# A change to a kernel

A Trainium2 kernel in Tile. Each change is traced through the code before it is run; then its result is given, and at the end why.

## The inputs

From the reference program:

~~~python
kernel_name = 'mk_adaln_attn_ffn_d1_seqx_r8_0d0b8c'
~~~

The reference program's inputs, by name, type and shape:

~~~text
x: float32 [64, 32, 512]
itok_B_0_15: int32 [64]
condB_codebook: float32 [64]
L0_cond_weights: float32 [16, 32, 32]
L0_attn_Wq: float32 [512, 4096]
L0_attn_bq: float32 [4096]
L0_attn_Wk: float32 [512, 4096]
L0_attn_bk: float32 [4096]
L0_attn_Wv: float32 [512, 4096]
L0_attn_bv: float32 [4096]
L0_attn_Wo: float32 [4096, 512]
L0_attn_bo: float32 [512]
L0_attn_gq: float32 [4096]
L0_attn_gk: float32 [4096]
L0_cond2_weight: float32 [512, 512]
L0_cond2_scale_log: float32 [512, 4, 1]
L0_cond2_lora_A: float32 [64, 512]
L0_cond2_lora_B: float32 [512, 64]
L0_ffn_A: float32 [8, 16, 512]
L0_ffn_B: float32 [8, 512, 16]
L0_ffn_Wr: float32 [8, 512]
L0_ffn_br: float32 [8]
~~~

## The kernel

This version passes the check below. Lines that stand in the diff are not repeated here, as marked.

~~~python
# ... lines 1 to 4 stand in the diff
from concourse.masks import make_identity
from concourse._compat import with_exitstack
F32 = mybir.dt.float32
FR = mybir.dt.float32r
I32 = mybir.dt.int32
AF = mybir.ActivationFunctionType
ALU = mybir.AluOpType
AX = mybir.AxisListType
P = 128
NB, C, T = 64, 32, 512
NTOK = NB * C
HD = 128
NH = 32
INNER = NH * HD
# ... lines 19 to 28 stand in the diff
    cp = ctx.enter_context(tc.tile_pool(name="const", bufs=1))
    big = ctx.enter_context(tc.tile_pool(name="big", bufs=1))
# ... lines 31 to 83 stand in the diff
        nc.vector.reciprocal(mx, mx)
        nc.vector.tensor_scalar(cb, cb, mx, None, ALU.mult)
        th = cp.tile([P, 63], F32, name="th")
        nc.vector.tensor_tensor(th, cb[:, 0:63], cb[:, 1:64], ALU.add)
        nc.vector.tensor_scalar(th, th, 0.5, None, ALU.mult)
        lo = cp.tile([P, 2, 64], F32, name="leaf_lo")
        hi = cp.tile([P, 2, 64], F32, name="leaf_hi")
        nc.vector.memset(lo[:, 0, 0:1], -BIG)
        nc.vector.memset(hi[:, 0, 0:1], BIG)
        n, cur = 1, 0
        while n < 64:
            span = 64 // n
            t = th[:, span // 2 - 1 :: span]
            l0, h0 = lo[:, cur, 0:n], hi[:, cur, 0:n]
            l1 = lo[:, 1 - cur, 0 : 2 * n].rearrange("p (n two) -> p two n", two=2)
            h1 = hi[:, 1 - cur, 0 : 2 * n].rearrange("p (n two) -> p two n", two=2)
            nc.vector.tensor_copy(l1[:, 0, :], l0)
            nc.vector.tensor_tensor(l1[:, 1, :], l0, t, ALU.max)
            nc.vector.tensor_tensor(h1[:, 0, :], h0, t, ALU.min)
# ... lines 103 to 389 stand in the diff
    ar = np.concatenate([a["L0_ffn_A"].reshape(128, T), a["L0_ffn_Wr"]], axis=0)
    arrays = {
        "x": a["x"],
# ... lines 393 to 404 stand in the diff
        "bt": a["L0_ffn_B"].transpose(0, 2, 1).reshape(128, T),
        "br": a["L0_ffn_br"],
    }
    nc = bacc.Bacc("TRN2", target_bir_lowering=False, num_devices=1)
    feed, args = {}, []
    for name, v in arrays.items():
        v = np.ascontiguousarray(v)
        feed[f"in_{name}"] = v
        args.append(nc.dram_tensor(f"in_{name}", v.shape, mybir.dt.from_np(v.dtype), kind="ExternalInput").ap())
    args.append(nc.dram_tensor("out_0", _OUT[0], mybir.dt.from_np(np.dtype(_OUT[1])), kind="ExternalOutput").ap())
    with tile.TileContext(nc) as tc:
        adaln_attn_ffn(tc, *args)
    r = run_bass_kernel_spmd(nc, [feed], core_ids=[0])
    return r.results[0]["out_0"]
~~~

## The check

Each version is built for the chip and then run in the instruction-level simulator with its race detector on. The run must end, and the outputs must be finite and agree with the reference within bounds. A version can fail by a data race, a semaphore race, a deadlock, NaN or inf, wrong values, a read of memory that it has not written, or a refusal by the build. The simulator fills memory that was never written with NaN and refuses most reads of bytes that still belong to an earlier tile. Tile gives a tile its slot at its first write; tiles of one tag take their slots in the order in which the code first writes them, while other ready work may be reordered; a deadlock over slots is found when the kernel is built.

## Change 1, to the kernel above

~~~diff
--- before.py
+++ after.py
@@ -1,4 +1,4 @@
-from contextlib import ExitStack
+import math
 import concourse.bass as bass
 import concourse.tile as tile
 from concourse import mybir
@@ -19,10 +19,13 @@
 NHALF = 2
 TH = NTOK // NHALF
 GH = TH // P
+NG = NTOK // P
 NBLK = TH // 512
 KC = T // P
 EPS = 1e-6
 BIG = 3.0e38
+W2K = 20
+WHL = 8
 @with_exitstack
 def adaln_attn_ffn(ctx, tc, x, itok, cbk, wcond, wqk, wvo, vecs, bo, w2, slog, lat, lbt, ar, bt, br, out):
     nc = tc.nc
@@ -31,53 +34,243 @@
     wp = ctx.enter_context(tc.tile_pool(name="wp", bufs=1))
     sp = ctx.enter_context(tc.tile_pool(name="small", bufs=1))
     pp = ctx.enter_context(tc.tile_pool(name="pp", bufs=1, space=bass.MemoryType.PSUM))
+    dp = ctx.enter_context(tc.tile_pool(name="dram", bufs=1, space=bass.MemoryType.DRAM))
     def psum(name):
-        return pp.tile([P, 512], F32, tag="mm", bufs=5, name=name)
+        return pp.tile([P, 512], F32, tag="mm", bufs=6, name=name)
     def psum2(name):
-        return pp.tile([P, 512], F32, tag="sp", bufs=3, name=name)
+        return pp.tile([P, 512], F32, tag="sp", bufs=2, name=name)
     def w2k(name, dt=F32):
-        return sp.tile([P, 512], dt, tag="w2k", bufs=11, name=name)
+        return sp.tile([P, 512], dt, tag="w2k", bufs=W2K, name=name)
+    def arena(i, dt, name):
+        return big.tile([P, 2, 512], dt, tag=f"u{i}", name=name)
+    def bcast(v, n, name, pool=cp):
+        t = pool.tile([P, n], v.dtype, name=name)
+        nc.scalar.dma_start(t, v.rearrange("(o n) -> o n", o=1).to_broadcast([P, n]))
+        return t
+    xf = x.rearrange("b c t -> (b c) t")
+    of = out.rearrange("b c t -> (b c) t")
     idx_f = cp.tile([P, NB], I32, name="idx_f")
     nc.sync.dma_start(idx_f, itok.rearrange("(o n) -> o n", o=1).to_broadcast([P, NB]))
     lane = cp.tile([P, 1], I32, name="lane")
     for j in range(4):
         nc.gpsimd.iota(lane[32 * j : 32 * j + 32, :], pattern=[[0, 1]], base=0, channel_multiplier=1)
-    idx = cp.tile([P, NTOK // P], I32, name="idx")
+    idx = cp.tile([P, NG], I32, name="idx")
     for j in range(4):
         q = slice(32 * j, 32 * j + 32)
         nc.vector.tensor_scalar(idx[q, :], idx_f.rearrange("p (g j) -> p j g", j=4)[q, j, :], float(C), None, ALU.mult)
-        nc.vector.tensor_tensor(idx[q, :], idx[q, :], lane[q, :].to_broadcast([32, NTOK // P]), ALU.add)
-    wc = cp.tile([P, NTOK // P, C], F32, name="wc")
-    for g in range(NTOK // P):
+        nc.vector.tensor_tensor(idx[q, :], idx[q, :], lane[q, :].to_broadcast([32, NG]), ALU.add)
+    wc = cp.tile([P, NG, C], F32, name="wc")
+    def gather(g):
         nc.gpsimd.indirect_dma_start(
             wc[:, g, :], None, wcond.rearrange("s c d -> (s c) d"),
             bass.IndirectOffsetOnAxis(ap=idx[:, g : g + 1], axis=0),
         )
-    vec = cp.tile([P, 5, NH], F32, name="vec")
-    nc.scalar.dma_start(vec, vecs)
-    bq, bk, bv = vec[:, 0, :], vec[:, 1, :], vec[:, 2, :]
-    gg = cp.tile([P, NH], F32, name="gg")
-    nc.vector.tensor_tensor(gg, vec[:, 3, :], vec[:, 4, :], ALU.mult)
-    ident = cp.tile([P, P], F32, name="ident")
-    make_identity(nc, ident)
-    ones = cp.tile([P, C], F32, name="ones")
-    nc.vector.memset(ones, 1.0)
-    bob = cp.tile([P, T], F32, name="bob")
-    nc.scalar.dma_start(bob, bo.rearrange("(o n) -> o n", o=1).to_broadcast([P, T]))
-    brb = cp.tile([P, 8], F32, name="brb")
-    nc.scalar.dma_start(brb, br.rearrange("(o n) -> o n", o=1).to_broadcast([P, 8]))
-    art = cp.tile([P, KC, 136], F32, name="art")
-    nc.scalar.dma_start(art, ar)
-    btt = cp.tile([P, T], F32, name="btt")
-    nc.scalar.dma_start(btt, bt)
-    bd = [cp.tile([P, 2, 4, P], F32, name=f"bd{i}") for i in range(2)]
-    for t in bd:
-        nc.gpsimd.memset(t, 0.0)
-    weff = big.tile([P, KC, T], F32, tag="weff", name="weff")
+    def split(dst_h, dst_l, src):
+        nc.scalar.copy(dst_h, src)
+        nc.vector.tensor_tensor(dst_l, src, dst_h.bitcast(F32), ALU.subtract)
+    def pair(tag, name):
+        return [big.tile([P, 2, 512], FR, tag=tag + e, name=name + e) for e in "hl"]
+    def hidden(hf, blk, A, f32s):
+        bdw = w2k(f"bdw{hf}_{blk}").rearrange("p (g t) -> p g t", g=4)
+        nc.vector.memset(bdw, 0.0)
+        xs = []
+        for g in range(4):
+            tg = hf * GH + 4 * blk + g
+            xt = w2k(f"x{tg}")
+            nc.sync.dma_start(xt, xf[tg * P : (tg + 1) * P, :])
+            xs.append(xt)
+        if hf == 0:
+            for g in range(4):
+                gather(4 * blk + g)
+        for g in range(4):
+            for j in range(4):
+                q = slice(32 * j, 32 * j + 32)
+                nc.vector.tensor_copy(bdw[q, g, q], wc[q, hf * GH + 4 * blk + g, :])
+        for k in range(2):
+            A[blk, k] = pair(f"a{blk}{k}", f"a{hf}_{blk}{k}")
+        for c in range(KC):
+            ps = psum(f"hid{hf}_{blk}_{c}")
+            for g in range(4):
+                nc.tensor.matmul(
+                    ps[:, g * P : (g + 1) * P], xs[g][:, c * P : (c + 1) * P], bdw[:, g, :], start=True, stop=True
+                )
+            f = w2k(f"hf{hf}_{blk}_{c}")
+            nc.scalar.copy(f, ps)
+            h, l = A[blk, c // 2]
+            split(h[:, c % 2, :], l[:, c % 2, :], f)
+            f32s[blk, c] = f
+    def combine(hf, A, f):
+        dst = {}
+        for i, s in enumerate(("s2", "s1", "s3", "s4")):
+            dst[s] = A[s] = [arena(2 * i + e, FR, f"{s}{hf}_{e}") for e in range(2)]
+        for k in range(2):
+            def t(name, a, b, op):
+                r = w2k(f"{name}{hf}_{k}")
+                nc.vector.tensor_tensor(r, a, b, op)
+                return r
+            s1 = t("s1", f[1, k], f[1, k + 2], ALU.add)
+            s2 = t("s2", s1, f[0, k], ALU.subtract)
+            split(dst["s2"][0][:, k, :], dst["s2"][1][:, k, :], s2)
+            split(dst["s1"][0][:, k, :], dst["s1"][1][:, k, :], s1)
+            s3 = t("s3", f[0, k], f[1, k], ALU.subtract)
+            split(dst["s3"][0][:, k, :], dst["s3"][1][:, k, :], s3)
+            s4 = t("s4", f[0, k + 2], s2, ALU.subtract)
+            split(dst["s4"][0][:, k, :], dst["s4"][1][:, k, :], s4)
+    def w_hi(name):
+        return wp.tile([P, 512], FR, tag="whi", bufs=WHL, name="h" + name)
+    def w_lo(name):
+        return wp.tile([P, 512], FR, tag="wlo", bufs=WHL, name="l" + name)
+    def w_raw(src, name):
+        raw = wp.tile([P, 7, 256], F32, tag="raw", bufs=2, name="r" + name)
+        nc.sync.dma_start(raw[:, 0:4, :], src.rearrange("p (s n) -> p s n", s=4))
+        return raw
+    def w_split(raw, sel, name):
+        n = len(range(7)[sel])
+        h, l = w_hi(name)[:, : n * 256], w_lo(name)[:, : n * 256]
+        split(h.rearrange("p (s n) -> p s n", s=n), l.rearrange("p (s n) -> p s n", s=n), raw[:, sel, :])
+        return h, l
+    def qk_weights(hf, p, i):
+        name = f"w{hf}_{p}_{i}"
+        r = w_raw(wqk[p, i], name)
+        b11, b12, b22, b21 = (r[:, s, :] for s in range(4))
+        nc.vector.tensor_tensor(r[:, 4, :], b22, b12, ALU.subtract)
+        nc.vector.tensor_tensor(b12, b12, b11, ALU.subtract)
+        nc.vector.tensor_tensor(r[:, 5, :], b22, b12, ALU.subtract)
+        nc.vector.tensor_tensor(r[:, 6, :], b21, r[:, 5, :], ALU.subtract)
+        res = {}
+        for k, (sel, prods) in enumerate((
+            (slice(0, 4, 3), (1, 2)), (slice(1, 6, 4), (5, 6)), (slice(2, 5, 2), (3, 7)), (slice(6, 7), (4,)),
+        )):
+            h, l = w_split(r, sel, f"{name}_{k}")
+            for e, prod in enumerate(prods):
+                res[prod] = (h[:, e * 256 : e * 256 + 256], l[:, e * 256 : e * 256 + 256])
+        return res
+    def mm3(ps, a, b, first, last):
+        (ah, al), (bh, bl) = a, b
+        nc.tensor.matmul(ps, al, bh, start=first, stop=False)
+        nc.tensor.matmul(ps, ah, bl, start=False, stop=False)
+        nc.tensor.matmul(ps, ah, bh, start=False, stop=last)
+    def phase_a(hf, A, first):
+        S = big.tile([P, NH // 2, 512], F32, tag="S", name=f"S{hf}")
+        sums = big.tile([P, 2, TH], F32, tag="sums", name=f"sums{hf}")
+        left = {1: A[0, 0], 2: A[0, 1], 3: A["s4"], 4: A[1, 1], 5: A["s1"], 6: A["s2"], 7: A["s3"]}
+        units = [(p, i) for p in range(NH // 2) for i in range(2)]
+        cur = first
+        prev, outs = {}, {}
+        for n, (p, i) in enumerate(units):
+            name = f"{hf}_{p}_{i}"
+            bias = (bq, bk)[i]
+            w = cur
+            def prod(k):
+                ps = psum(f"p{k}{name}")
+                for t in range(2):
+                    s = slice(t * P, t * P + P)
+                    mm3(ps, (w[k][0][:, s], w[k][1][:, s]), (left[k][0][:, t, :], left[k][1][:, t, :]), t == 0, t == 1)
+                return ps
+            def finish(e, blk, t, p=p, i=i, name=name):
+                h = 2 * p + e
+                acc = sums[:, i, blk * 512 : blk * 512 + 512]
+                if p == 0 and e == 0:
+                    nc.scalar.activation(acc, t, AF.Square)
+                else:
+                    sq = w2k(f"sq{name}_{e}_{blk}")
+                    nc.scalar.activation(sq, t, AF.Square)
+                    nc.gpsimd.tensor_tensor(acc, acc, sq, ALU.add)
+                if i == 1:
+                    nc.scalar.activation(t, t, AF.Copy, scale=gg[:, h : h + 1])
+                outs[i, e, blk] = t
+            def plus(u, ps, tag):
+                t = w2k(f"{tag}{name}")
+                nc.vector.tensor_tensor(t, u, ps, ALU.add)
+                return t
+            def result(u, ps, e, blk):
+                h = 2 * p + e
+                t = w2k(f"c{name}_{e}_{blk}")
+                nc.vector.scalar_tensor_tensor(t, ps, bias[:, h : h + 1], u, ALU.add, ALU.add)
+                finish(e, blk, t)
+            p1 = prod(1)
+            u1 = w2k(f"u1{name}")
+            nc.scalar.copy(u1, p1)
+            result(u1, prod(2), 0, 0)
+            u2 = plus(u1, prod(6), "u2")
+            if i == 0 and p > 0:
+                scores(hf, p - 1, prev, S)
+            p5 = prod(5)
+            u4 = plus(u2, p5, "u4")
+            if n + 1 < len(units):
+                cur = qk_weights(hf, *units[n + 1])
+            u3 = plus(u2, prod(7), "u3")
+            result(u3, p5, 1, 1)
+            result(u4, prod(3), 1, 0)
+            result(u3, prod(4), 0, 1)
+            if i == 1:
+                prev, outs = outs, {}
+        scores(hf, NH // 2 - 1, prev, S)
+        return S, sums
+    def scores(hf, p, outs, S):
+        ps = psum2(f"s{hf}_{p}")
+        for e in range(2):
+            for blk in range(NBLK):
+                q, k = outs[0, e, blk], outs[1, e, blk]
+                for b in range(16):
+                    j, col = b % 4, e * 256 + (4 * blk + b // 4) * 32
+                    nc.tensor.matmul(
+                        ps[32 * j : 32 * j + 32, col : col + 32], q[:, b * 32 : b * 32 + 32], k[:, b * 32 : b * 32 + 32],
+                        start=True, stop=True,
+                    )
+        nc.scalar.copy(S[:, p, :], ps)
+    def rms(hf, sums):
+        vps = psum2(f"var{hf}")
+        for g in range(GH):
+            nc.tensor.matmul(vps[:, 256 + 2 * g : 258 + 2 * g], sums[:, 0, g * P : (g + 1) * P], ones[:, 0:2], start=True, stop=True)
+        for b in range(TH // C):
+            j = b % 4
+            nc.tensor.matmul(
+                vps[32 * j : 32 * j + 32, (b // 4) * 32 : (b // 4) * 32 + 32], ones, sums[:, 1, b * 32 : b * 32 + 32],
+                start=True, stop=True,
+            )
+        n = 256 + 2 * GH
+        var, rs, t, F = (w2k(f"{s}{hf}")[:, :n] for s in ("var", "rs", "rst", "Fw"))
+        F = sp.tile([P, 256], F32, tag="F", bufs=1, name=f"F{hf}")
+        nc.vector.tensor_scalar(var, vps[:, :n], 1.0 / INNER, EPS, ALU.mult, ALU.add)
+        nc.scalar.activation(rs, var, AF.Sqrt)
+        nc.vector.reciprocal(rs, rs)
+        nc.vector.tensor_tensor(t, rs, rs, ALU.mult)
+        nc.vector.tensor_tensor(t, t, var, ALU.mult)
+        nc.vector.tensor_scalar(t, t, -0.5, 1.5, ALU.mult, ALU.add)
+        nc.vector.tensor_tensor(rs, rs, t, ALU.mult)
+        rq = rs[:, 256:n].rearrange("p (g two) -> p g two", two=2)[:, :, 0:1].to_broadcast([P, GH, 32])
+        nc.vector.tensor_tensor(
+            F.rearrange("p (g k) -> p g k", g=GH), rs[:, 0:256].rearrange("p (g k) -> p g k", g=GH), rq, ALU.mult
+        )
+        nc.vector.tensor_scalar(F, F, 1.0 / (HD ** 0.5), None, ALU.mult)
+        return F
     meff = cp.tile([P, KC, 136], F32, name="meff")
-    def quant_setup():
-        cb = cp.tile([P, 64], F32, name="cb")
-        nc.scalar.dma_start(cb, cbk.rearrange("(o n) -> o n", o=1).to_broadcast([P, 64]))
+    def exp_full(v):
+        n = v.shape[1]
+        e = lambda name, dt=F32: cp.tile([P, n], dt, name=name)
+        k, r, p, kh, a = (e(f"exp_{c}") for c in "krpha")
+        rnd = 12582912.0
+        nc.vector.tensor_scalar(v, v, -110.0, 100.0, ALU.max, ALU.min)
+        nc.vector.tensor_scalar(k, v, math.log2(math.e), rnd, ALU.mult, ALU.add)
+        nc.vector.tensor_scalar(k, k, rnd, None, ALU.subtract)
+        nc.vector.scalar_tensor_tensor(r, k, -0.693359375, v, ALU.mult, ALU.add)
+        nc.vector.scalar_tensor_tensor(r, k, 2.12194440e-4, r, ALU.mult, ALU.add)
+        nc.vector.tensor_scalar(p, r, 1.0 / 40320, None, ALU.mult)
+        for d in (5040, 720, 120, 24, 6, 2, 1):
+            nc.vector.scalar_tensor_tensor(p, p, 1.0 / d, r, ALU.add, ALU.mult)
+        nc.vector.tensor_scalar(p, p, 1.0, None, ALU.add)
+        nc.vector.tensor_scalar(kh, k, 0.5, rnd, ALU.mult, ALU.add)
+        nc.vector.tensor_scalar(kh, kh, rnd, None, ALU.subtract)
+        nc.vector.tensor_tensor(k, k, kh, ALU.subtract)
+        for i, t in enumerate((k, kh)):
+            nc.vector.tensor_scalar(a, t, 127.0, 8388608.0, ALU.add, ALU.mult)
+            bits = e(f"exp_bits{i}", I32)
+            nc.vector.tensor_copy(bits, a)
+            nc.vector.tensor_tensor(p, p, bits.bitcast(F32), ALU.mult)
+        return p
+    def quant_tables():
+        cb = bcast(cbk, 64, "cb")
         mx = cp.tile([P, 1], F32, name="cbmax")
         nc.vector.tensor_reduce(mx, cb, AX.X, ALU.max, apply_absolute_value=True)
         nc.vector.tensor_scalar(mx, mx, 1e-8, None, ALU.max)
@@ -103,287 +296,260 @@
             nc.vector.tensor_copy(h1[:, 1, :], h0)
             n, cur = 2 * n, 1 - cur
         lo, hi = lo[:, cur, :], hi[:, cur, :]
-        reach = cp.tile([P, 64], F32, name="reach")
+        reach, keep, val, last, step = (cp.tile([P, 64], F32, name=s) for s in ("reach", "keep", "val", "last", "step"))
         nc.vector.tensor_tensor(reach, lo, hi, ALU.is_lt)
-        keep = cp.tile([P, 64], F32, name="keep")
         nc.vector.tensor_scalar(keep, reach, -1.0, 1.0, ALU.mult, ALU.add)
-        val = cp.tile([P, 64], F32, name="val")
         nc.vector.tensor_tensor(val, reach, cb, ALU.mult)
-        last = cp.tile([P, 64], F32, name="last")
         nc.vector.tensor_tensor_scan(last, keep, val, 0.0, ALU.mult, ALU.add)
-        step = cp.tile([P, 64], F32, name="step")
         nc.vector.tensor_copy(step[:, 0:1], val[:, 0:1])
         nc.vector.tensor_tensor(step[:, 1:64], cb[:, 1:64], last[:, 0:63], ALU.subtract)
         nc.vector.tensor_tensor(step[:, 1:64], step[:, 1:64], reach[:, 1:64], ALU.mult)
-        sc = cp.tile([P, KC, 4], F32, name="sc")
-        nc.scalar.dma_start(sc, slog)
-        nc.scalar.activation(sc, sc, AF.Exp)
-        rsc = cp.tile([P, KC, 4], F32, name="rsc")
+        sl = cp.tile([P, 4 * KC], F32, name="sl")
+        nc.scalar.dma_start(sl, slog)
+        sc = exp_full(sl)
+        rsc = cp.tile([P, 4 * KC], F32, name="rsc")
         nc.vector.reciprocal(rsc, sc)
-        la = cp.tile([64, T], F32, name="la")
-        nc.scalar.dma_start(la, lat)
-        lb = cp.tile([64, T], F32, name="lb")
-        nc.scalar.dma_start(lb, lbt)
-        nc.scalar.dma_start(weff, w2.rearrange("(c p) i -> p c i", p=P))
-        return lo, step, sc, rsc, la, lb
-    def quant_steps():
-        lo, step, sc, rsc, la, lb = quant_setup()
+        return lo, step, sc.rearrange("p (c g) -> p c g", c=KC), rsc.rearrange("p (c g) -> p c g", c=KC)
+    def quant_steps(c):
+        lo, step, sc, rsc = tables
+        nd = arena(6, F32, f"nd{c}")
+        nrm, delta = nd[:, 0, :], nd[:, 1, :]
+        ac = arena(7, F32, f"ac{c}")
+        acc, art = ac[:, 0, :], ac[:, 1, 0:136]
+        la, lb = w2k(f"la{c}"), w2k(f"lb{c}")
+        nc.scalar.dma_start(la[0:64, :], lat)
+        nc.scalar.dma_start(lb[0:64, 0:P], lbt[:, c * P : (c + 1) * P])
+        nc.scalar.dma_start(nrm, w2[c * P : (c + 1) * P, :])
+        nc.scalar.dma_start(art, ar[:, c, :])
+        ps = psum(f"lora{c}")
+        nc.tensor.matmul(ps, lb[0:64, 0:P], la[0:64, :], start=True, stop=True)
+        nc.scalar.activation(delta, ps, AF.Copy, scale=0.5)
+        nc.vector.tensor_tensor(nrm, nrm, delta, ALU.add)
+        n3 = nrm.rearrange("p (g i) -> p g i", g=4)
+        nc.vector.tensor_tensor(n3, n3, rsc[:, c, :].unsqueeze(2).to_broadcast([P, 4, P]), ALU.mult)
         yield
+        for j in range(64):
+            if j == 0:
+                nc.vector.tensor_scalar(acc, nrm, lo[:, 0:1], step[:, 0:1], ALU.is_gt, ALU.mult)
+            else:
+                m = w2k(f"qm{c}_{j}")
+                nc.vector.tensor_scalar(m, nrm, lo[:, j : j + 1], step[:, j : j + 1], ALU.is_gt, ALU.mult)
+                nc.gpsimd.tensor_tensor(acc, acc, m, ALU.add)
+            yield
+        nc.vector.tensor_tensor(acc, acc, nrm, ALU.subtract)
+        nc.vector.tensor_tensor(acc, acc, nrm, ALU.add)
+        a3 = acc.rearrange("p (g i) -> p g i", g=4)
+        nc.vector.tensor_tensor(a3, a3, sc[:, c, :].unsqueeze(2).to_broadcast([P, 4, P]), ALU.mult)
+        nc.vector.tensor_tensor(acc, acc, delta, ALU.add)
+        yield
+        for i in range(KC):
+            ps = psum(f"meff{c}_{i}")
+            nc.tensor.matmul(ps[:, :136], acc[:, i * P : (i + 1) * P], art, start=True, stop=True)
+            if c == 0:
+                nc.scalar.copy(meff[:, i, :], ps[:, :136])
+            else:
+                nc.vector.tensor_tensor(meff[:, i, :], meff[:, i, :], ps[:, :136], ALU.add)
+            yield
+    def tail(tg, x1):
+        ps = psum(f"xt{tg}")
         for c in range(KC):
-            ps = psum(f"lora{c}")
-            nc.tensor.matmul(ps, lb[:, c * P : (c + 1) * P], la, start=True, stop=True)
-            delta = sp.tile([P, T], F32, tag="delta", bufs=1, name=f"delta{c}")
-            nc.scalar.activation(delta, ps, AF.Copy, scale=0.5)
-            nrm = sp.tile([P, T], F32, tag="nrm", bufs=1, name=f"nrm{c}")
-            nc.vector.tensor_tensor(nrm, weff[:, c, :], delta, ALU.add)
-            n3 = nrm.rearrange("p (g i) -> p g i", g=4)
-            nc.vector.tensor_tensor(n3, n3, rsc[:, c, :].unsqueeze(2).to_broadcast([P, 4, P]), ALU.mult)
-            acc = weff[:, c, :]
-            yield
-            for j in range(64):
-                if j == 0:
-                    nc.vector.tensor_scalar(acc, nrm, lo[:, 0:1], step[:, 0:1], ALU.is_gt, ALU.mult)
-                else:
-                    m = sp.tile([P, T], F32, tag="qm", bufs=2, name=f"qm{c}_{j}")
-                    nc.vector.tensor_scalar(m, nrm, lo[:, j : j + 1], step[:, j : j + 1], ALU.is_gt, ALU.mult)
-                    nc.gpsimd.tensor_tensor(acc, acc, m, ALU.add)
-                yield
-            nc.vector.tensor_tensor(acc, acc, nrm, ALU.subtract)
-            nc.vector.tensor_tensor(acc, acc, nrm, ALU.add)
-            a3 = acc.rearrange("p (g i) -> p g i", g=4)
-            nc.vector.tensor_tensor(a3, a3, sc[:, c, :].unsqueeze(2).to_broadcast([P, 4, P]), ALU.mult)
-            nc.vector.tensor_tensor(acc, acc, delta, ALU.add)
-            yield
-        for i in range(KC):
-            ps = psum(f"meff{i}")
-            for c in range(KC):
-                nc.tensor.matmul(
-                    ps[:, :136], weff[:, c, i * P : (i + 1) * P], art[:, c, :], start=(c == 0), stop=(c == KC - 1)
-                )
-            nc.scalar.copy(meff[:, i, :], ps[:, :136])
+            nc.tensor.transpose(ps[:, c * P : (c + 1) * P], x1[:, c * P : (c + 1) * P], ident)
+        x1t = w2k(f"x1t{tg}")
+        nc.scalar.copy(x1t, ps)
         yield
-    quant = quant_steps()
-    def quant_go(n):
-        for _ in range(n):
-            if next(quant, 0) == 0:
-                return
-    def split(src_dram, name):
-        raw = wp.tile([P, 512], F32, tag="raw", bufs=4, name=f"raw{name}")
-        nc.sync.dma_start(raw, src_dram)
-        hi = wp.tile([P, 512], FR, tag="whi", bufs=6, name=f"whi{name}")
-        lo = wp.tile([P, 512], FR, tag="wlo", bufs=6, name=f"wlo{name}")
-        nc.scalar.copy(hi, raw)
-        nc.vector.tensor_tensor(lo, raw, hi.bitcast(F32), ALU.subtract)
-        return hi, lo
-    def mm3(ps, a, b, k, nk):
-        (ah, al), (bh, bl) = a, b
-        nc.tensor.matmul(ps, al, bh, start=(k == 0), stop=False)
-        nc.tensor.matmul(ps, ah, bl, start=False, stop=False)
-        nc.tensor.matmul(ps, ah, bh, start=False, stop=(k == nk - 1))
-    xf = x.rearrange("b c t -> (b c) t")
-    of = out.rearrange("b c t -> (b c) t")
-    def do_half(hf):
-        base = hf * GH
-        hh = [big.tile([P, KC, 512], FR, tag=f"hh{b}", name=f"hh{hf}_{b}") for b in range(NBLK)]
-        hl = [big.tile([P, KC, 512], FR, tag=f"hl{b}", name=f"hl{hf}_{b}") for b in range(NBLK)]
-        for blk in range(NBLK):
-            bdw = w2k(f"bdw{hf}_{blk}").rearrange("p (g t) -> p g t", g=4)
-            nc.gpsimd.memset(bdw, 0.0)
+        low = psum(f"low{tg}")
+        for c in range(KC):
+            nc.tensor.matmul(low[:, :136], x1t[:, c * P : (c + 1) * P], meff[:, c, :], start=(c == 0), stop=(c == KC - 1))
+        lg = sp.tile([P, 8], F32, tag="lg", bufs=2, name=f"lg{tg}")
+        mx = sp.tile([P, 1], F32, tag="lmx", bufs=2, name=f"lmx{tg}")
+        sm = sp.tile([P, 1], F32, tag="lsm", bufs=2, name=f"lsm{tg}")
+        nc.vector.tensor_tensor(lg, low[:, 128:136], brb, ALU.add)
+        nc.vector.tensor_reduce(mx, lg, AX.X, ALU.max)
+        nc.vector.tensor_scalar(lg, lg, mx, None, ALU.subtract)
+        nc.scalar.activation(lg, lg, AF.Exp)
+        nc.vector.tensor_reduce(sm, lg, AX.X, ALU.add)
+        nc.vector.tensor_scalar(sm, sm, 1.0 / 16.0, None, ALU.mult)
+        nc.vector.reciprocal(sm, sm)
+        ls = sp.tile([P, P], F32, tag="ls", bufs=2, name=f"ls{tg}")
+        nc.vector.scalar_tensor_tensor(
+            ls.rearrange("p (h r) -> p h r", h=8), low[:, 0:128].rearrange("p (h r) -> p h r", h=8), sm,
+            lg.unsqueeze(2).to_broadcast([P, 8, 16]), ALU.mult, ALU.mult,
+        )
+        yield
+        ps = psum(f"lst{tg}")
+        nc.tensor.transpose(ps[:, :P], ls, ident)
+        lst = sp.tile([P, P], F32, tag="lst", bufs=2, name=f"lst{tg}")
+        nc.scalar.copy(lst, ps[:, :P])
+        yield
+        ps = psum(f"out{tg}")
+        nc.tensor.matmul(ps, lst, btt, start=True, stop=True)
+        o = w2k(f"o{tg}")
+        nc.vector.tensor_tensor(o, ps, x1, ALU.add)
+        nc.sync.dma_start(of[tg * P : (tg + 1) * P, :], o)
+        yield
+    def softmax(hf, g2, S, F):
+        name = f"{hf}_{g2}"
+        t = w2k(f"t{name}")
+        t3 = t.rearrange("p (h k) -> p h k", h=2)
+        nc.vector.tensor_tensor(t3, S[:, g2, :].rearrange("p (h k) -> p h k", h=2), F.unsqueeze(1).to_broadcast([P, 2, 256]), ALU.mult)
+        r = t.rearrange("p (n k) -> p n k", k=32)
+        mx = sp.tile([P, 16], F32, tag="mx", bufs=2, name=f"mx{name}")
+        nc.vector.tensor_reduce(mx, r, AX.X, ALU.max)
+        nc.gpsimd.tensor_tensor(r, r, mx.unsqueeze(2).to_broadcast([P, 16, 32]), ALU.subtract)
+        nc.scalar.activation(t, t, AF.Exp)
+        sm = sp.tile([P, 16], F32, tag="sm", bufs=2, name=f"sm{name}")
+        nc.vector.tensor_reduce(sm, r, AX.X, ALU.add)
+        nc.vector.reciprocal(sm, sm)
+        nc.gpsimd.tensor_tensor(r, r, sm.unsqueeze(2).to_broadcast([P, 16, 32]), ALU.mult)
+        return t.rearrange("p (h g k) -> p h g k", h=2, g=GH)
+    def phase_b(hf, A, S, F, side, near_end):
+        bd = [arena(i, F32, f"bd{hf}_{i}").rearrange("p i (g q) -> p i g q", g=4) for i in range(2)]
+        for t in bd:
+            nc.gpsimd.memset(t, 0.0)
+        bob = w2k(f"bo{hf}")
+        nc.scalar.dma_start(bob, bo.rearrange("(o n) -> o n", o=1).to_broadcast([P, T]))
+        xa = []
+        for i in range(GH // 2):
+            t = arena(2 + i, F32, f"xa{hf}_{i}")
+            r0 = (hf * GH + 2 * i) * P
+            nc.sync.dma_start(t, xf[r0 : r0 + 2 * P, :].rearrange("(g p) t -> p g t", p=P))
+            for g in range(2):
+                nc.gpsimd.tensor_tensor(t[:, g, :], t[:, g, :], bob, ALU.add)
+                xa.append(t[:, g, :])
+        def load_group(g2):
+            name = f"{hf}_{g2}"
+            r = w_raw(wvo[g2, 0], "v" + name)
+            vw = [w_split(r, slice(2 * i, 2 * i + 2), f"v{name}_{i}") for i in range(2)]
+            pr = softmax(hf, g2, S, F)
+            r = w_raw(wvo[g2, 1], "o" + name)
+            ow = [w_split(r, slice(2 * i, 2 * i + 2), f"o{name}_{i}") for i in range(2)]
+            return vw, ow, pr
+        def values(n, grp):
+            blk = n % NBLK
+            vw, ow, pr = grp
+            vs = []
+            for gp in range(2):
+                ps = psum(f"v{hf}_{n}_{gp}")
+                for g in range(2):
+                    tk = slice((2 * gp + g) * P, (2 * gp + g + 1) * P)
+                    for c in range(KC):
+                        ah, al = A[blk, c // 2]
+                        vh, vl = vw[c // 2]
+                        w = slice((c % 2) * 256, (c % 2) * 256 + 256)
+                        mm3(
+                            ps[:, g * 256 : (g + 1) * 256], (ah[:, c % 2, tk], al[:, c % 2, tk]), (vh[:, w], vl[:, w]),
+                            c == 0, c == KC - 1,
+                        )
+                v = w2k(f"v{hf}_{n}_{gp}")
+                nc.scalar.copy(v, ps)
+                vs.append(v)
+            bdt = bd[n % 2]
             for j in range(4):
                 q = slice(32 * j, 32 * j + 32)
-                nc.vector.tensor_copy(bdw[q, :, q], wc[q, base + 4 * blk : base + 4 * blk + 4, :])
-            xs = []
-            for g in range(4):
-                tg = base + 4 * blk + g
-                xt = w2k(f"x{tg}")
-                nc.sync.dma_start(xt, xf[tg * P : (tg + 1) * P, :])
-                xs.append(xt)
-            for c in range(KC):
-                ps = psum(f"hid{hf}_{blk}_{c}")
+                nc.vector.transpose(bdt[q, :, :, q], pr[q, :, 4 * blk : 4 * blk + 4, :])
+            return vs, bdt
+        def attend(n, vs, bdt):
+            ath = [w2k(f"ath{hf}_{n}_{i}", FR) for i in range(2)]
+            atl = [w2k(f"atl{hf}_{n}_{i}", FR) for i in range(2)]
+            for i in range(2):
+                ps = psum2(f"pv{hf}_{n}_{i}")
                 for g in range(4):
                     nc.tensor.matmul(
-                        ps[:, g * P : (g + 1) * P], xs[g][:, c * P : (c + 1) * P], bdw[:, g, :],
-                        start=True, stop=True,
+                        ps[:, g * P : (g + 1) * P], vs[g // 2][:, (g % 2) * 256 + i * P : (g % 2) * 256 + (i + 1) * P],
+                        bdt[:, i, g, :], start=True, stop=True,
                     )
-                nc.scalar.copy(hh[blk][:, c, :], ps)
-                nc.vector.tensor_tensor(hl[blk][:, c, :], ps, hh[blk][:, c, :].bitcast(F32), ALU.subtract)
-        S = big.tile([P, NH, 256], F32, tag="S", name=f"S{hf}")
-        sums = big.tile([P, 2, TH], F32, tag="sums", name=f"sums{hf}")
-        for h in range(NH):
-            ws = [split(wqk[h, :, i * 512 : i * 512 + 512], f"qk{hf}_{h}_{i}") for i in range(2)]
-            s_ps = psum2(f"s{hf}_{h}")
-            for blk in range(NBLK):
-                s = slice(blk * 512, blk * 512 + 512)
-                qk = []
+                h = 2 * (n // NBLK) + i
+                b = bv[:, h : h + 1]
+                nc.scalar.activation(ath[i], ps, AF.Identity, bias=b)
+                nc.vector.scalar_tensor_tensor(atl[i], ps, b, ath[i].bitcast(F32), ALU.add, ALU.subtract)
+            return ath, atl
+        def project(n, grp, ath, atl):
+            blk = n % NBLK
+            vw, ow, pr = grp
+            for g in range(4):
+                ps = psum(f"o{hf}_{n}_{g}")
+                tk = slice(g * P, (g + 1) * P)
                 for i in range(2):
-                    ps = psum(f"p{hf}_{h}_{blk}_{i}")
-                    for c in range(KC):
-                        w = slice(c * P, (c + 1) * P)
-                        mm3(ps, (ws[i][0][:, w], ws[i][1][:, w]), (hh[blk][:, c, :], hl[blk][:, c, :]), c, KC)
-                    t = w2k(f"qk{hf}_{h}_{blk}_{i}")
-                    b = (bq, bk)[i][:, h : h + 1]
-                    sq = w2k(f"sq{hf}_{h}_{blk}_{i}")
-                    if h == 0:
-                        sq = sums[:, i, s]
-                    if i == 0:
-                        nc.scalar.activation(t, ps, AF.Identity, bias=b)
-                    else:
-                        nc.vector.tensor_scalar(t, ps, b, gg[:, h : h + 1], ALU.add, ALU.mult)
-                    nc.scalar.activation(sq, ps, AF.Square, bias=b)
-                    if h > 0:
-                        nc.gpsimd.tensor_tensor(sums[:, i, s], sums[:, i, s], sq, ALU.add)
-                    qk.append(t)
-                for b in range(16):
-                    j, col = b % 4, (4 * blk + b // 4) * 32
-                    nc.tensor.matmul(
-                        s_ps[32 * j : 32 * j + 32, col : col + 32],
-                        qk[0][:, b * 32 : b * 32 + 32], qk[1][:, b * 32 : b * 32 + 32],
-                        start=True, stop=True,
-                    )
-            nc.vector.tensor_copy(S[:, h, :], s_ps[:, :256])
-            if hf == 0:
-                quant_go(5)
-        vps = psum(f"var{hf}")
-        for g in range(GH):
-            nc.tensor.matmul(vps[:, 256 + 2 * g : 258 + 2 * g], sums[:, 0, g * P : (g + 1) * P], ones[:, 0:2], start=True, stop=True)
-        for b in range(TH // C):
-            j = b % 4
-            nc.tensor.matmul(
-                vps[32 * j : 32 * j + 32, (b // 4) * 32 : (b // 4) * 32 + 32], ones, sums[:, 1, b * 32 : b * 32 + 32],
-                start=True, stop=True,
-            )
-        n = 256 + 2 * GH
-        var = sp.tile([P, n], F32, tag="var", bufs=1, name=f"varv{hf}")
-        nc.vector.tensor_scalar(var, vps[:, :n], 1.0 / INNER, EPS, ALU.mult, ALU.add)
-        rs = sp.tile([P, n], F32, tag="rs", bufs=1, name=f"rs{hf}")
-        nc.scalar.activation(rs, var, AF.Sqrt)
-        nc.vector.reciprocal(rs, rs)
-        t = sp.tile([P, n], F32, tag="rst", bufs=1, name=f"rst{hf}")
-        nc.vector.tensor_tensor(t, rs, rs, ALU.mult)
-        nc.vector.tensor_tensor(t, t, var, ALU.mult)
-        nc.vector.tensor_scalar(t, t, -0.5, 1.5, ALU.mult, ALU.add)
-        nc.vector.tensor_tensor(rs, rs, t, ALU.mult)
-        F = sp.tile([P, 256], F32, tag="F", bufs=1, name=f"F{hf}")
-        rq = rs[:, 256:n].rearrange("p (g two) -> p g two", two=2)[:, :, 0:1].to_broadcast([P, GH, 32])
-        nc.vector.tensor_tensor(
-            F.rearrange("p (g k) -> p g k", g=GH), rs[:, 0:256].rearrange("p (g k) -> p g k", g=GH), rq, ALU.mult
-        )
-        nc.vector.tensor_scalar(F, F, 1.0 / (HD ** 0.5), None, ALU.mult)
-        xa = big.tile([P, GH, T], F32, tag="xa", name=f"xa{hf}")
-        nc.sync.dma_start(xa, xf[base * P : (base + GH) * P, :].rearrange("(g p) t -> p g t", p=P))
-        for g in range(GH):
-            nc.gpsimd.tensor_tensor(xa[:, g, :], xa[:, g, :], bob, ALU.add)
-        def softmax(h0, name):
-            t = w2k(f"t{name}")
-            t3 = t.rearrange("p (h k) -> p h k", h=2)
-            nc.vector.tensor_tensor(t3, S[:, h0 : h0 + 2, :], F.unsqueeze(1).to_broadcast([P, 2, 256]), ALU.mult)
-            r = t.rearrange("p (n k) -> p n k", k=32)
-            mx = sp.tile([P, 16], F32, tag="mx", bufs=2, name=f"mx{name}")
-            nc.vector.tensor_reduce(mx, r, AX.X, ALU.max)
-            nc.gpsimd.tensor_tensor(r, r, mx.unsqueeze(2).to_broadcast([P, 16, 32]), ALU.subtract)
-            nc.scalar.activation(t, t, AF.Exp)
-            sm = sp.tile([P, 16], F32, tag="sm", bufs=2, name=f"sm{name}")
-            nc.vector.tensor_reduce(sm, r, AX.X, ALU.add)
-            nc.vector.reciprocal(sm, sm)
-            nc.gpsimd.tensor_tensor(r, r, sm.unsqueeze(2).to_broadcast([P, 16, 32]), ALU.mult)
-            return t.rearrange("p (h g k) -> p h g k", h=2, g=GH)
-        nbd = [0]
-        for g2 in range(NH // 2):
-            h0 = 2 * g2
-            vw = [split(wvo[g2, :, i * 512 : i * 512 + 512], f"v{hf}_{g2}_{i}") for i in range(2)]
-            ow = [split(wvo[g2, :, 1024 + i * 512 : 1536 + i * 512], f"o{hf}_{g2}_{i}") for i in range(2)]
-            pr = softmax(h0, f"{hf}_{g2}")
-            for blk in range(NBLK):
-                name = f"{hf}_{g2}_{blk}"
-                vs = []
-                for gp in range(2):
-                    ps = psum(f"v{name}_{gp}")
-                    for g in range(2):
-                        for c in range(KC):
-                            tk = slice((2 * gp + g) * P, (2 * gp + g + 1) * P)
-                            w = slice((c % 2) * 256, (c % 2) * 256 + 256)
-                            vh, vl = vw[c // 2]
-                            mm3(ps[:, g * 256 : (g + 1) * 256], (hh[blk][:, c, tk], hl[blk][:, c, tk]), (vh[:, w], vl[:, w]), c, KC)
-                    v = w2k(f"v{name}_{gp}")
-                    nc.scalar.copy(v, ps)
-                    vs.append(v)
-                bdt = bd[nbd[0] % 2]
-                nbd[0] += 1
-                for j in range(4):
-                    q = slice(32 * j, 32 * j + 32)
-                    nc.vector.transpose(bdt[q, :, :, q], pr[q, :, 4 * blk : 4 * blk + 4, :])
-                ath = [sp.tile([P, 512], FR, tag="ath", bufs=3, name=f"ath{name}_{i}") for i in range(2)]
-                atl = [sp.tile([P, 512], FR, tag="atl", bufs=3, name=f"atl{name}_{i}") for i in range(2)]
-                for i in range(2):
-                    ps = psum2(f"pv{name}_{i}")
-                    for g in range(4):
-                        nc.tensor.matmul(
-                            ps[:, g * P : (g + 1) * P], vs[g // 2][:, (g % 2) * 256 + i * P : (g % 2) * 256 + (i + 1) * P],
-                            bdt[:, i, g, :], start=True, stop=True,
-                        )
-                    b = bv[:, h0 + i : h0 + i + 1]
-                    nc.scalar.activation(ath[i], ps, AF.Identity, bias=b)
-                    nc.vector.scalar_tensor_tensor(atl[i], ps, b, ath[i].bitcast(F32), ALU.add, ALU.subtract)
-                for g in range(4):
-                    ps = psum(f"o{name}_{g}")
-                    tk = slice(g * P, (g + 1) * P)
-                    for i in range(2):
-                        mm3(ps, (ath[i][:, tk], atl[i][:, tk]), ow[i], i, 2)
-                    nc.vector.tensor_tensor(xa[:, 4 * blk + g, :], xa[:, 4 * blk + g, :], ps, ALU.add)
-                if hf == 0:
-                    quant_go(4)
-        quant_go(1000)
-        for blk in range(NBLK):
-            la_ = sp.tile([P, 4, 136], F32, tag="lowall", bufs=1, name=f"lowall{hf}_{blk}")
-            for g in range(4):
-                name = f"{hf}_{blk}_{g}"
-                xg = xa[:, 4 * blk + g, :]
-                ps = psum(f"xt{name}")
-                for c in range(KC):
-                    nc.tensor.transpose(ps[:, c * P : (c + 1) * P], xg[:, c * P : (c + 1) * P], ident)
-                x1t = w2k(f"x1t{name}")
-                nc.scalar.copy(x1t, ps)
-                ps = psum2(f"low{name}")
-                for c in range(KC):
-                    nc.tensor.matmul(ps[:, :136], x1t[:, c * P : (c + 1) * P], meff[:, c, :], start=(c == 0), stop=(c == KC - 1))
-                nc.scalar.copy(la_[:, g, :], ps[:, :136])
-            lg = sp.tile([P, 4, 8], F32, tag="lg", bufs=1, name=f"lg{hf}_{blk}")
-            nc.vector.tensor_tensor(lg, la_[:, :, 128:136], brb.unsqueeze(1).to_broadcast([P, 4, 8]), ALU.add)
-            mx = sp.tile([P, 4], F32, tag="lmx", bufs=1, name=f"lmx{hf}_{blk}")
-            nc.vector.tensor_reduce(mx, lg, AX.X, ALU.max)
-            nc.vector.tensor_tensor(lg, lg, mx.unsqueeze(2).to_broadcast([P, 4, 8]), ALU.subtract)
-            nc.scalar.activation(lg, lg, AF.Exp)
-            sm = sp.tile([P, 4], F32, tag="lsm", bufs=1, name=f"lsm{hf}_{blk}")
-            nc.vector.tensor_reduce(sm, lg, AX.X, ALU.add)
-            nc.vector.reciprocal(sm, sm)
-            nc.vector.tensor_scalar(sm, sm, 16.0, None, ALU.mult)
-            nc.vector.tensor_tensor(lg, lg, sm.unsqueeze(2).to_broadcast([P, 4, 8]), ALU.mult)
-            for g in range(4):
-                name = f"{hf}_{blk}_{g}"
-                ls = sp.tile([P, P], F32, tag="ls", bufs=2, name=f"ls{name}")
-                nc.vector.tensor_tensor(
-                    ls.rearrange("p (h r) -> p h r", h=8), la_[:, g, 0:128].rearrange("p (h r) -> p h r", h=8),
-                    lg[:, g, :].unsqueeze(2).to_broadcast([P, 8, 16]), ALU.mult,
-                )
-                ps = psum2(f"lst{name}")
-                nc.tensor.transpose(ps[:, :P], ls, ident)
-                lst = sp.tile([P, P], F32, tag="lst", bufs=2, name=f"lst{name}")
-                nc.scalar.copy(lst, ps[:, :P])
-                ps = psum(f"out{name}")
-                nc.tensor.matmul(ps, lst, btt, start=True, stop=True)
-                o = w2k(f"o{name}")
-                nc.vector.tensor_tensor(o, ps, xa[:, 4 * blk + g, :], ALU.add)
-                tg = base + 4 * blk + g
-                nc.sync.dma_start(of[tg * P : (tg + 1) * P, :], o)
-    for hf in range(NHALF):
-        do_half(hf)
+                    mm3(ps, (ath[i][:, tk], atl[i][:, tk]), ow[i], i == 0, i == 1)
+                xg = xa[4 * blk + g]
+                nc.vector.tensor_tensor(xg, xg, ps, ALU.add)
+                side(n)
+        grps = {0: load_group(0)}
+        prev = None
+        last = NBLK * NH // 2 - 1
+        for n in range(last + 1):
+            g2, blk = divmod(n, NBLK)
+            vs, bdt = values(n, grps[g2])
+            if blk == NBLK - 1 and g2 + 1 < NH // 2:
+                grps[g2 + 1] = load_group(g2 + 1)
+            near_end(n - last)
+            if prev is not None:
+                project(*prev)
+            prev = (n, grps[g2], *attend(n, vs, bdt))
+        project(*prev)
+        return xa
+    A, f32s = [{}, {}], [{}, {}]
+    hidden(0, 0, A[0], f32s[0])
+    vec = cp.tile([P, 5, NH], F32, name="vec")
+    nc.scalar.dma_start(vec, vecs)
+    bq, bk, bv = vec[:, 0, :], vec[:, 1, :], vec[:, 2, :]
+    gg = cp.tile([P, NH], F32, name="gg")
+    nc.vector.tensor_tensor(gg, vec[:, 3, :], vec[:, 4, :], ALU.mult)
+    first = [qk_weights(0, 0, 0), None]
+    hidden(0, 1, A[0], f32s[0])
+    combine(0, A[0], f32s[0])
+    for g in range(GH, NG):
+        gather(g)
+    ones = cp.tile([P, C], F32, name="ones")
+    nc.vector.memset(ones, 1.0)
+    S, sums = phase_a(0, A[0], first[0])
+    F = rms(0, sums)
+    ident = cp.tile([P, P], F32, name="ident")
+    make_identity(nc, ident)
+    brb = bcast(br, 8, "brb")
+    btt = cp.tile([P, T], F32, name="btt")
+    nc.scalar.dma_start(btt, bt)
+    tables = quant_tables()
+    def chain(*gens):
+        for g in gens:
+            yield from g
+    def go(gen, n):
+        for _ in range(n):
+            if next(gen, 0) == 0:
+                return
+    todo = chain(quant_steps(0), quant_steps(1))
+    def begin_next(n):
+        if n == 0:
+            hidden(1, 0, A[1], f32s[1])
+            first[1] = qk_weights(1, 0, 0)
+    xa = phase_b(0, A[0], S, F, lambda n: go(todo, 1 + (n % 4 == 0)), begin_next)
+    go(todo, 1000)
+    spill = dp.tile([TH, T], F32, name="x1_half")
+    for g in range(GH):
+        nc.sync.dma_start(spill[g * P : (g + 1) * P, :], xa[g])
+    hidden(1, 1, A[1], f32s[1])
+    combine(1, A[1], f32s[1])
+    S, sums = phase_a(1, A[1], first[1])
+    F = rms(1, sums)
+    def early_tail(g):
+        x1 = w2k(f"x1_{g}")
+        nc.sync.dma_start(x1, spill[g * P : (g + 1) * P, :])
+        yield from tail(g, x1)
+    todo1 = chain(quant_steps(2), quant_steps(3), *(early_tail(g) for g in range(GH)))
+    xa = phase_b(1, A[1], S, F, lambda n: go(todo1, 2 if n < 18 or n % 2 else 1), lambda n: None)
+    go(todo1, 1000)
+    for g in range(GH):
+        go(tail(GH + g, xa[g]), 10)
 _OUT = ((NB, C, T), "float32")
 def kernel(**inputs):
     import numpy as np
     import concourse.bacc as bacc
     from concourse.bass_utils import run_bass_kernel_spmd
     a = {k: np.asarray(v) for k, v in inputs.items()}
-    wq, wk = (a[f"L0_attn_W{n}"].reshape(KC, P, NH, HD).transpose(2, 1, 0, 3) for n in "qk")
+    def quads(w):
+        w = w.reshape(2, 2, P, NH // 2, 2, HD).transpose(3, 2, 0, 4, 1, 5)
+        return np.stack([w[:, :, 0, 0], w[:, :, 0, 1], w[:, :, 1, 1], w[:, :, 1, 0]], axis=2)
+    wqk = np.stack([quads(a["L0_attn_Wq"]), quads(a["L0_attn_Wk"])], axis=1).reshape(NH // 2, 2, P, 1024)
     wv = a["L0_attn_Wv"].reshape(KC, P, NH // 2, 256).transpose(2, 1, 0, 3).reshape(NH // 2, P, 1024)
     wo = a["L0_attn_Wo"].reshape(NH // 2, 2, P, T).transpose(0, 2, 1, 3).reshape(NH // 2, P, 1024)
     vecs = [a[f"L0_attn_{n}"].reshape(NH, P).T for n in ("bq", "bk", "bv", "gq", "gk")]
@@ -393,12 +559,12 @@
         "itok": a["itok_B_0_15"],
         "cbk": a["condB_codebook"],
         "wcond": a["L0_cond_weights"],
-        "wqk": np.stack([wq, wk], axis=2).reshape(NH, P, 1024),
-        "wvo": np.concatenate([wv, wo], axis=2),
+        "wqk": wqk,
+        "wvo": np.stack([wv, wo], axis=1),
         "vecs": np.stack(vecs, axis=1),
         "bo": a["L0_attn_bo"],
         "w2": a["L0_cond2_weight"],
-        "slog": a["L0_cond2_scale_log"].reshape(KC, P, 4).transpose(1, 0, 2),
+        "slog": a["L0_cond2_scale_log"].reshape(KC, P, 4).transpose(1, 0, 2).reshape(P, 16),
         "lat": a["L0_cond2_lora_A"],
         "lbt": a["L0_cond2_lora_B"].T,
         "ar": ar.T.reshape(KC, P, 136).transpose(1, 0, 2),
~~~

### Trace

1. The diff in order.
 - Imports: `ExitStack` goes, `math` comes; `NG`, `W2K = 20`, `WHL = 8` are added.
 - Pools: a DRAM pool `dp`; PSUM tags "mm" 6 and "sp" 2; "w2k" 20 buffers; arena tags `u0`..`u7`.
 - Setup moves into `gather`, `bcast`, `hidden` and `combine`; the block pairs use tags `a{blk}{k}{h,l}`.
 - Weights: `w_raw`, `w_split`, `qk_weights` with tags "raw", "whi", "wlo".
 - `phase_a` computes Q and K by seven products (Strassen-Winograd) and fills `S` and `sums`; `scores` and `rms` follow.
 - The quantiser becomes `exp_full`, `quant_tables`, `quant_steps(c)`; `tail`, `softmax`, `phase_b`, a DRAM spill and a new driver follow.
 - Host: `wqk`, `wvo`, `slog` are laid out anew.

2. PSUM: every tile is `[P, 512]` F32, 2 KiB, one bank. 6 + 2 = 8 banks, exactly the eight that the Trainium skill gives per partition.

3. SBUF per partition. w2k 20 × 2048 = 40960; arenas 8 × 4096 = 32768; the eight `a` tags 32768; `S` 16 × 512 × 4 = 32768; `sums` 8192; whi and wlo 16 × 2048 = 32768; raw 2 × 7168 = 14336. Sum 194560. Const tiles: idx_f 256, lane 32, idx 64, wc 2048, vec 640, gg 128, ones 128, ident 512, brb 32, btt 2048, meff 2176, cb 256, cbmax 32, th 256, leaf_lo and leaf_hi 1024, five of 256 = 1280, sl 64, exp tiles 7 × 64 = 448, rsc 64: 11488. Small: F 1024, ls 1024, lst 1024, mx and sm 256, lg, lmx and lsm 192: 3520. Total 209568 bytes, against about 208 KiB = 212992. It fits by about 3,200 bytes.

4. Are the seven products the right ones? `b12` becomes T1 = B12 − B11, slot 5 is T2 = B22 − T1, slot 4 is T3 = B22 − B12, slot 6 is B21 − T2. `left` pairs product 1 with A11, 2 with A12, 3 with s4, 4 with A22, 5 with s1, 6 with s2, 7 with s3. Then C11 = p1 + p2, C12 = p1 + p6 + p5 + p3, C22 = p1 + p6 + p7 + p5, C21 = p1 + p6 + p7 + p4, with p4's sign taken into slot 6. The host order `[0,0], [0,1], [1,1], [1,0]` agrees with `b11, b12, b22, b21`. The algebra holds.

5. Does w2k starve in `phase_a`? Each unit writes u1, u2, u3, u4, four `c` and up to four `sq`. The eight `c` tiles of a pair live until `scores`, which is issued in the next pair's first unit after u2. At that point 8 + u1, c, sq, u2 = 12 tiles are live out of 20, with slots taken from those that are free. No cycle appears.

6. Does `begin_next` at n = 31 overwrite live data? `hidden(1, 0, ...)` writes tags `a00`, `a01`, last read by `values(30)`; `values(31)` reads block 1. Its w2k load is 1 + 4 + 4 on top of four `ath`/`atl`, two `v` and one softmax tile: 16, and a mask tile still leaves room. For whi, group 15 holds 4 slots and `qk_weights(1, 0, 0)` takes the 4 of group 14, whose last `project` came earlier. Closed.

7. Who writes `sums` first? It is allocated by `sums = big.tile([P, 2, TH], F32, tag="sums", ...)`, and no memset of it is printed in `phase_a`. Its only writers are in `finish`: `if p == 0 and e == 0: nc.scalar.activation(acc, t, AF.Square)`, and otherwise `nc.gpsimd.tensor_tensor(acc, acc, sq, ALU.add)`, where `acc = sums[:, i, blk * 512 : blk * 512 + 512]`. The initialising branch must therefore come first for each (i, blk).

8. First trip, hf = 0, p = 0, i = 0, calls in code order:
 - `result(u1, prod(2), 0, 0)`: e 0, blk 0, writes `sums[:, 0, 0:512]`.
 - `result(u3, p5, 1, 1)`: e 1, blk 1, takes the else branch and reads `sums[:, 0, 512:1024]`.
 - `result(u4, prod(3), 1, 0)`: e 1, blk 0, adds to written bytes.
 - `result(u3, prod(4), 0, 1)`: e 0, blk 1, and only now stores Square to `sums[:, 0, 512:1024]`.
 So block 1 is accumulated into before it is initialised.

9. Could the scheduler run the Square store first? The add reads and writes the same bytes and is traced earlier, so the later store is held behind it as write-after-read. Could an earlier tile have filled the bytes? `sums` has its own tag with one buffer and this is its first tile, so nothing wrote them. The GpSimd add reads 2 KiB per partition that were never written. The same happens at i = 1 on `sums[:, 1, 512:1024]`.

10. What follows if the read is let through? The sum is NaN, then Square overwrites it, and head 1's squares are lost for block 1. Middle trip p = 8 adds both heads in both blocks, so block 1 ends with 31 heads' squares while `rms` still divides by `INNER`. In the second half the tile's slot holds the first half's bytes, and the same read meets an earlier tile's data.

11. Remaining places. `rms` asks for an `F` from w2k that is never written and so takes no slot; the real `F` comes from tag "F". `exp_full` ends its polynomial at (… + 1)·r + 1 and scales by two powers of two, both sound. `tail` scales `sm` by 1/16 before the reciprocal, giving 16/sum. The GpSimd operands `acc`, `sq`, `m`, `r` and `xa` in the new code are all in SBUF, as that engine requires. The spilled `x1_half` rows are written before `early_tail` loads them.

12. Weighing. Nothing found stops the build: space, banks and slots close. The fault met first in the run is in the first unit of `phase_a`: the add for e = 1, blk = 1 precedes the store for e = 0, blk = 1 on every schedule. The forecast is a read of never-written memory in `sums`; the NaN it makes and the lost head rank behind it.

Verdict before the run: it reads memory that it has not written, or goes out of bounds (chance of passing: 3 in 100).

### Result

The version read memory that it had not written, or went out of bounds.

~~~text
RuntimeError: Attempt to read data for sbuf tensor sums0_339 (id: 66) accessed memory that's uninitialized
~~~

## Trying a fix

Steps 8 and 9 already found this fault: `sums0_339` is the tile named `sums0`, of hf = 0; 339 and id 66 are tool numbering. The repair can give each (i, blk) its Square store at p = 0's first call: e = 0 for block 0, e = 1 for block 1.

~~~diff
--- before.py
+++ after.py
@@ -171,5 +171,5 @@
                 h = 2 * p + e
                 acc = sums[:, i, blk * 512 : blk * 512 + 512]
-                if p == 0 and e == 0:
+                if p == 0 and e == blk:
                     nc.scalar.activation(acc, t, AF.Square)
                 else:
~~~

The calls run as (e, blk) = (0, 0), (1, 1), (1, 0), (0, 1), so `e == blk` stores first in both blocks and the other head is then added, for both values of i and both halves. All 32 heads count. At p = 0 there are still two `sq` tiles per unit, so no space total changes. The risk left is a fault that this early stop hid, in `phase_b`, the quantiser or the spill; steps 4 to 6 recount well. Chance of passing: 86 in 100.

The patched version passed the check.

The run confirms that the one-line patch lets the version pass; the patched version was not run on a chip. It cures the fault, adds no ordering and gives up no part of the change. The passing run also bears out that nothing hidden in `phase_b`, the quantiser or the spill fails this check. The same line serves both values of i and both halves, so no other place needs mending.

## Why change 1 failed

The rule is store before accumulate: the storing call must be the first to reach each slice. It comes from the code's call order, and both runs agree with it. The former kernel was protected by `if h == 0:` with `sq = sums[:, i, s]`, which stored each block first. A chip would be harmed too (not run): `rms` divides 31 heads' squares by `INNER` for block 1, so the scores are scaled wrongly.

The trace in hindsight. The forecast reached the real cause. Step 8 decided it, by listing the four calls of the first unit, and step 9 closed the possible escape by reordering. Recounted: 8 PSUM banks, 194560 + 11488 + 3520 = 209568 bytes, about 3,200 spare, 12 live tiles in `phase_a`, 16 at n = 31, 31 heads left in block 1. The patched version shows that space, slots, the seven products and the later phases meet the check, as steps 2 to 6 and 11 had argued from the code. The consequences in step 10 were not run; the second-half read there comes from the same line, and the patched version does not have it.

To carry over. When a change reorders the calls that feed an accumulator, as a seven-product scheme does here, list the calls per accumulated slice and check that the storing branch is the first to reach each slice, or that the slice is zeroed first and every call adds.
